# A change to a kernel

A Trainium2 kernel in Tile for eight cores. Each change is traced through the code before it is run; then its result is given, and at the end why.

## The inputs

From the reference program:

~~~python
kernel_name = 'mk_adaln_d2_jaxref_r8_d86b5f'
~~~

The reference program's inputs, by name, type and shape, before any split over the cores:

~~~text
L0_attn_x: bfloat16 [8, 512, 128]
L0_attn_w_qkv: bfloat16 [384, 128]
L0_attn_w_out: bfloat16 [128, 128]
L0_ffn_gate_kernel: bfloat16 [128, 8]
L0_ffn_w0_kernel: bfloat16 [8, 128, 256]
L0_ffn_w1_kernel: bfloat16 [8, 128, 256]
L0_ffn_wo_kernel: bfloat16 [8, 256, 128]
L0_c: bfloat16 [8, 128]
L0_wmod: bfloat16 [128, 768]
L1_attn_ln_g: bfloat16 [128]
L1_attn_ln_b: bfloat16 [128]
L1_attn_W_hidden: bfloat16 [128, 512]
L1_attn_b_hidden: bfloat16 [512]
L1_attn_W_qk: bfloat16 [128, 256]
L1_attn_b_qk: bfloat16 [256]
L1_attn_os_gamma: bfloat16 [2, 256]
L1_attn_os_beta: bfloat16 [2, 256]
L1_attn_W_out: bfloat16 [256, 128]
L1_attn_b_out: bfloat16 [128]
L1_ffn_w1: bfloat16 [8, 128, 512]
L1_ffn_b1: bfloat16 [8, 512]
L1_ffn_w2: bfloat16 [8, 512, 128]
L1_ffn_b2: bfloat16 [8, 128]
L1_c: bfloat16 [8, 128]
L1_wmod: bfloat16 [128, 768]
~~~

## The kernel

This version passes the check below. Parts that the changes do not touch are left out, as marked.

~~~python
import contextlib
import ml_dtypes
import numpy as np
import concourse.bass as bass
from concourse import mybir
F32 = mybir.dt.float32
BF = mybir.dt.bfloat16
I32 = mybir.dt.int32
ALU = mybir.AluOpType
ACTF = mybir.ActivationFunctionType
AX = mybir.AxisListType
ET = mybir.EngineType
PSUM = bass.MemoryType.PSUM
CORES = ("core_a", "core_b", "hbm")
NCORES = 8
S = 512
D = 128
NH = 16
NE = 8
EPS = 1e-5
SHIFT = 73.0
DEN_FLOOR = 1e-37
RD_LIMIT = 1e32
NT = S // 128
CT = 2
W = CT * 128
NCH = NT // CT
def input_shard_spec():
    return {
        "L0_attn_x": (CORES, None, None),
        "L0_c": (CORES, None),
        "L1_c": (CORES, None),
        "L1_ffn_w1": (CORES, None, None),
        "L1_ffn_b1": (CORES, None),
        "L1_ffn_w2": (CORES, None, None),
        "L1_ffn_b2": (CORES, None),
    }
# ... lines 38 to 47 left out
    block = (col[:, None] // 8 == swap[None, :] // 8).astype(np.float32)
# ... lines 49 to 61 left out
def kernel(tc, ins, outs):
# ... lines 63 to 68 left out
    V, A, P, G = nc.vector, nc.scalar, nc.tensor, nc.gpsimd
    with (
        tc.tile_pool(name="cst", bufs=1) as cst,
        tc.tile_pool(name="wk", bufs=3) as wk,
        tc.tile_pool(name="pp", bufs=6) as pp,
        tc.tile_pool(name="sp6", bufs=4) as sp6,
        tc.tile_pool(name="wk2", bufs=2) as wk2,
        tc.tile_pool(name="wk1", bufs=1) as wk1,
        contextlib.ExitStack() as stack,
    ):
        ps0_stack = contextlib.ExitStack()
        ps0 = ps0_stack.enter_context(tc.tile_pool(name="ps0", bufs=1, space=PSUM))
        early = [ps0.tile([128, 512], F32, name="early%d" % i) for i in range(8)]
        def sb(shape, dt, name):
            return cst.tile(shape, dt, name=name)
        def bank(shape, name, dt=F32):
            return psP.tile(shape, dt, name=name, tag="P")
# ... lines 86 to 117 left out
        wh = sb([128, 512], BF, "wh")
# ... lines 119 to 121 left out
        brow = sb([1, 512 + 256 + 512], BF, "brow")
# ... lines 123 to 134 left out
        fw1 = sb([128, 512], BF, "fw1")
# ... lines 136 to 139 left out
        one = sb([1, W], BF, "one")
# ... lines 141 to 154 left out
        def ln_stats(src, nt):
            st = wk.tile([128, nt, 6], F32, name="st", tag="st")
            mv = wk.tile([128, nt, 2], F32, name="mv", tag="mv")
            for i in range(nt):
                V.bn_stats(st[:, i, :], src[:, i, :])
            for i in range(nt):
                V.bn_aggr(mv[:, i, :], st[:, i, :])
            ve = wk.tile([128, nt], F32, name="ve", tag="ve")
            V.tensor_scalar_add(ve[:], mv[:, :, 1], EPS)
            rs = wk.tile([128, nt], F32, name="rs", tag="rs")
            G.tensor_tensor(rs[:], ve[:], neg_half[:, 0:nt], ALU.pow)
            return mv, rs
        def normalize(dst, src, mv, rs, nt):
            for i in range(nt):
                V.tensor_scalar(dst[:, i, :], src[:, i, :], mv[:, i, 0:1], rs[:, i : i + 1], ALU.subtract, ALU.mult)
        def transposes(tp, src, nt):
            for i in range(nt):
                P.transpose(tp[:, i, :], src[:, i, :], ident)
            return tp.rearrange("p t c -> p (t c)")
        def transpose_to(src, nt, name):
            return transposes(bank([128, nt, 128], name, BF)[:], src, nt)
        def mod_cols(ps, l, slots):
            for k, s in enumerate(slots):
                for hl in range(2):
                    P.matmul(
                        ps[:, k : k + 1], wm[:, l, s * D : (s + 1) * D], sc_hl[:, hl, l : l + 1], start=hl == 0, stop=hl == 1
                    )
# ... lines 182 to 191 left out
        def rope(ps, dst, ch):
            rp = wk1.tile([128, 2, W], BF, name="rp", tag="rp")
            V.tensor_mul(rp[:], ps, cs[:, ch])
            V.tensor_add(dst[ch][0:64, 0, :], rp[0:64, 0, :], rp[0:64, 1, :])
            V.tensor_add(dst[ch][64:128, 1, :], rp[64:128, 0, :], rp[64:128, 1, :])
        def project(t, ch, ps):
            for r in range(2):
                P.matmul(ps[:, r, :], wqk_t[:, t, r * 128 : (r + 1) * 128], h1t[ch][:])
            return ps
        def mask_q(ch, j):
            for g in range(4):
                h = 4 * g + j
                V.tensor_scalar_mul(qm[ch][j][:, g, :], qh[ch][:, g // 2, :], heads[:, h : h + 1])
        with tc.manual_schedule(engines={ET.Pool, ET.DVE, ET.PE, ET.Activation}):
            wz_ps, wt_ps, tp0, tp1, k0_ps, q0_ps, k1_ps, kn_ps = early
            c_ps = kn_ps
            def dummies(n):
                for _ in range(n):
                    P.matmul(wz_ps[:, 0:256], wz[:, 0:128], wz[:])
# ... lines 211 to 254 left out
            def two(t):
                return t[:].rearrange("p (r w) -> p r w", r=2)
# ... lines 257 to 267 left out
            rp = wk1.tile([128, 2, W], BF, name="rp", tag="rp")
# ... lines 269 to 273 left out
            A.activation(qh[0][64:128, 0, :], q0_ps[0:64, 0:W], ACTF.Square)
            A.activation(qh[0][0:64, 1, :], q0_ps[64:128, 0:W], ACTF.Square)
            P.matmul(wt_ps[:, 0:128], wq_n[:, 2, :], ident)
            A.copy(wv_t[:], wt_ps[:, 0:128])
            for ch in range(NCH):
                A.activation(kh[ch][64:128, 0, :], kscale[64:128, :], ACTF.Copy, scale=kmax[64:128, :])
                A.activation(kh[ch][0:64, 1, :], kscale[0:64, :], ACTF.Copy, scale=kmax[0:64, :])
            mask_q(0, 0)
            rope(two(k1_ps), kh, 1)
            v_ps = kn_ps[:].rearrange("p (t d) -> p t d", t=NT)
            for t in range(NT):
                P.matmul(v_ps[:, t, :], h1t[t // CT][:, (t % CT) * 128 : (t % CT + 1) * 128], wv_t[:])
            dummies(3)
# ... lines 287 to 293 left out
        ps_stack = contextlib.ExitStack()
        psS = ps_stack.enter_context(tc.tile_pool(name="psS", bufs=3, space=PSUM, reuse_waits="tile"))
        psP = ps_stack.enter_context(tc.tile_pool(name="psP", bufs=2, space=PSUM, reuse_waits="tile"))
        mb = sb([128, 8], F32, "mb")
        wot = sb([128, D], BF, "wot")
        wo_g = [sb([128, 4, D], BF, "wo_g%d" % e) for e in range(0, NE, 2)]
        fw2_g = sb([128, 4, D], BF, "fw2_g")
        wout_g = sb([128, 2, D], BF, "wout_g")
# ... lines 302 to 304 left out
        scb = sb([128, 2, 2, 128], BF, "scb")
        x_mid = [sb([128, CT, D], F32, "x_mid_%d" % ch) for ch in range(NCH)]
        x_2 = [sb([128, CT, D], F32, "x_2_%d" % ch) for ch in range(NCH)]
        x_2p = [sb([128, CT, D], F32, "x_2p_%d" % ch) for ch in range(NCH)]
        x_3 = [sb([128, CT, D], F32, "x_3_%d" % ch) for ch in range(NCH)]
# ... lines 310 to 312 left out
        ot = [sb([128, W], BF, "ot%d" % ch) for ch in range(NCH)]
        h2t = [sb([128, W], BF, "h2t%d" % ch) for ch in range(NCH)]
        hw = [[sb([128, 2, W], BF, "hw%d_%d" % (ch, e)) for e in range(0, NE, 2)] for ch in range(NCH)]
        rd_max = sb([128, NCH], F32, "rd_max")
        rd_t = [sb([128, W], F32, "rd%d" % ch) for ch in range(NCH)]
        wgt = [sb([128, CT, 8], BF, "wgt%d" % ch) for ch in range(NCH)]
        gt = [[sb([128, 2, W], BF, "gt%d_%d" % (ch, e)) for e in range(NE)] for ch in range(NCH)]
        bad = sb([128, NCH], BF, "bad")
        flag = sb([1, 1], I32, "flag")
        def gate_floor(dst, src, tmp, half):
            V.tensor_scalar_max(tmp[0], src, 0.25)
            V.scalar_tensor_tensor(tmp[0], src, -1.0, tmp[0], ALU.mult, ALU.max)
            V.tensor_scalar(tmp[1], src, 0.0, 1.0 if half else 2.0, ALU.is_ge, ALU.mult)
            V.scalar_tensor_tensor(dst, tmp[1], -0.5 if half else -1.0, tmp[0], ALU.add, ALU.mult)
        def prep_cols():
            ps = bank([128, 8], "mb_ps")
            mod_cols(ps, 0, (2, 3, 4))
            mod_cols(ps[:, 3:5], 1, (3, 4))
            for l in range(2):
                P.matmul(ps[:, 5 + l : 6 + l], lnrow[:, l, :], one[:, 0:1])
            V.tensor_copy(mb[:, 0:7], ps[:, 0:7])
            V.tensor_scalar_add(mb[:, 2:3], mb[:, 2:3], 1.0)
            V.tensor_scalar_add(mb[:, 4:5], mb[:, 4:5], 1.0)
            tmp = wk.tile([128, 2], F32, name="gtmp", tag="gtmp")
            gate_floor(mb[:, 0:1], mb[:, 0:1], (tmp[:, 0:1], tmp[:, 1:2]), False)
            wo_s = sb([128, D], BF, "wo_s")
            V.tensor_scalar_mul(wo_s[:], wo_n[:], mb[:, 0:1])
            yield
            ps = bank([128, D], "wot_ps")
            P.matmul(ps[:], wo_s[:], ident)
            V.tensor_copy(wot[:], ps[:])
        def prep_rows():
            V.tensor_copy(scb[:], sc_hl[:].unsqueeze(3).to_broadcast([128, 2, 2, 128]))
            wmr = wm[:].rearrange("p l (s d) -> p l s d", s=6)
            ps = bank([128, 4, D], "mr_ps")
            for hl in range(2):
                P.matmul(ps[:, 0:3, :], scb[:, hl, 1, :], wmr[:, 1, 0:3, :], start=hl == 0, stop=hl == 1)
            yield
            for hl in range(2):
                P.matmul(ps[:, 3, :], scb[:, hl, 1, :], wmr[:, 1, 5, :], start=hl == 0, stop=hl == 1)
            V.tensor_copy(rowp[:, 0, :], ps[:, 0, :])
            V.tensor_scalar_add(rowp[:, 1, :], ps[:, 1, :], 1.0)
            gsrc = sb([128, 3, D], F32, "gsrc")
            gtmp = sb([128, 2, 3, D], F32, "grow_tmp")
            V.tensor_copy(gsrc[:, 0:2, :], ps[:, 2:4, :])
            gate_floor(grow[:, 0:2, :], gsrc[:, 0:2, :], (gtmp[:, 0, 0:2], gtmp[:, 1, 0:2]), False)
            yield
            ps = bank([128, D], "mr_ps2")
            for hl in range(2):
                P.matmul(ps[:], scb[:, hl, 0, :], wmr[:, 0, 5, :], start=hl == 0, stop=hl == 1)
            V.tensor_copy(gsrc[:, 2, :], ps[:])
            gate_floor(grow[:, 2, :], gsrc[:, 2, :], (gtmp[:, 0, 2], gtmp[:, 1, 2]), True)
            for e in range(0, NE * 2, 4):
                G.tensor_mul(wo_g[e // 4][:], wo[:, e : e + 4, :], grow[:, 2:3, :].to_broadcast([128, 4, D]))
            G.tensor_mul(wout_g[:], wout[:], grow[:, 0:1, :].to_broadcast([128, 2, D]))
            G.tensor_mul(gbias[:], bo_r[:], grow[:, 0:2, :])
            G.tensor_mul(fw2_g[:], fw2[:], grow[:, 1:2, :].to_broadcast([128, 4, D]))
        def prep_q(ch):
            ps = project(0, ch, bank([128, 2, W], "q_ps1"))
            rope(ps[:], qh, ch)
            G.tensor_mul(qh[ch][64:128, 0, :], qh[ch][0:64, 0, :], qh[ch][0:64, 0, :])
            G.tensor_mul(qh[ch][0:64, 1, :], qh[ch][64:128, 1, :], qh[ch][64:128, 1, :])
            for j in range(4):
                yield
                mask_q(ch, j)
        def heat(ps, n):
            for _ in range(n):
                P.matmul(ps, wz[:, 0:128], wz[:, 0 : ps.shape[-1]])
        pv = [None] * NCH
        def scores(ch, j, kc):
            sp = psS.tile([128, 4, W], F32, name="sp", tag="S")
            for g in range(4):
                for c in range(4):
                    P.matmul(
                        sp[32 * c : 32 * c + 32, g, :],
                        kh[kc // CT][:, g // 2, (kc % CT) * 128 + 32 * c : (kc % CT) * 128 + 32 * c + 32],
                        qm[ch][j][:, g, :],
                        tile_position=(0, 32 * c),
                    )
            return sp
        def exp(sp):
            pt = pp.tile([128, 4, W], BF, name="pt", tag="pt")
            A.activation(pt[:], sp[:], ACTF.Exp)
            return pt
        def values(ch, j, kc, pt):
            first, last = j == 0 and kc == 0, j == 3 and kc == NT - 1
            if first:
                pv[ch] = bank([128, 2, W], "pv%d" % ch)
                for g in range(4):
                    P.matmul(
                        pv[ch][32 * g : 32 * g + 32, 1, :], one[:, 0:32], tiny[:],
                        start=True, stop=False, tile_position=(0, 32 * g), skip_group_check=True,
                    )
            for n in range(2):
                for g in range(4):
                    wts = vm[j][:, kc, 32 * g : 32 * g + 32] if n == 0 else ones_j[:, j, :]
                    P.matmul(
                        pv[ch][32 * g : 32 * g + 32, n, :], wts, pt[:, g, :],
                        start=False, stop=last, tile_position=(0, 32 * g), skip_group_check=True,
                    )
        def finish_attention(ch):
            rd = rd_t[ch]
            for i in range(CT):
                o = slice(i * 128, (i + 1) * 128)
                V.reciprocal(rd[:, o], pv[ch][:, 1, o])
                V.tensor_mul(ot[ch][:, o], pv[ch][:, 0, o], rd[:, o])
        def check_sums(ch):
            V.reduce_max(rd_max[:, ch : ch + 1], rd_t[ch][:], axis=AX.X)
            V.tensor_scalar(bad[:, ch : ch + 1], rd_max[:, ch : ch + 1], RD_LIMIT, None, ALU.is_gt)
        def l0_front(ch, warm_up=0):
            ts = slice(ch * CT, (ch + 1) * CT)
            op = bank([128, CT, D], "op")
            heat(op[:].rearrange("p t d -> p (t d)"), warm_up)
            for i in range(CT):
                P.matmul(op[:, i, :], ot[ch][:, i * 128 : (i + 1) * 128], wot[:])
            V.tensor_add(x_mid[ch][:], op[:], x_b[:, ts, :])
            mv, rs = ln_stats(x_mid[ch][:], CT)
            yield
            xn = wk.tile([128, CT, D], BF, name="xn2", tag="xn")
            normalize(xn, x_mid[ch][:], mv, rs, CT)
            yield
            tp = bank([128, CT * 64], "tp2")
            heat(tp[:], 2 * warm_up)
            tp = transposes(tp[:].bitcast(BF).rearrange("p (t c) -> p t c", t=CT), xn, CT)
            yield
            V.tensor_scalar(h2t[ch][:], tp, mb[:, 2:3], mb[:, 1:2], ALU.mult, ALU.add)
            yield
            lp = bank([128, 256], "lp")
            heat(lp[:], warm_up // 2)
            lp = lp[:, 0 : CT * NE].rearrange("p (t n) -> p t n", t=CT)
            for i in range(CT):
                P.matmul(lp[:, i, :], h2t[ch][:, i * 128 : (i + 1) * 128], gate_w[:])
            yield
            lg = lg16[:, ts, :]
            V.tensor_copy(lg[:, :, 0:8], lp)
            top = wk.tile([128, CT, 8], F32, name="top", tag="top")
            rep = wk.tile([128, CT, 16], F32, name="rep", tag="rep")
            for i in range(CT):
                V.max(top[:, i, :], lg[:, i, 0:8])
            mid = wk.tile([128, CT], F32, name="mid", tag="mid")
            V.tensor_add(mid[:], top[:, :, 0], top[:, :, 1])
            ex = wk.tile([128, CT, 8], F32, name="ex", tag="ex")
            V.scalar_tensor_tensor(
                ex[:], mid[:].unsqueeze(2).to_broadcast([128, CT, 8]), -0.5, lg[:, :, 0:8], ALU.mult, ALU.add
            )
            V.tensor_copy(mr_vals[:, ts, 0:2], top[:, :, 0:2])
            for i in range(CT):
                V.match_replace(rep[:, i, :], mr_vals[:, ch * CT + i, :], lg[:, i, :], 3.0e38)
            msk = wk.tile([128, CT, 8], F32, name="msk", tag="msk")
            V.tensor_scalar(msk[:], rep[:, :, 0:8], 2.0e38, None, ALU.is_ge)
            yield
            A.activation(ex[:], ex[:], ACTF.Tanh)
            yield
            V.scalar_tensor_tensor(wgt[ch][:], ex[:], 1.0, msk[:], ALU.add, ALU.mult)
        def weigh(ch, small=False, warm_up=0):
            n = 2 if small else 4
            for e0 in range(0, NE, n):
                bc = bank([128, 2, W], "bc") if small else psS.tile([128, 4, W], F32, name="bc", tag="S")
                heat(bc[:, 0, :], warm_up if e0 == 0 else 0)
                for e in range(n):
                    for i in range(CT):
                        P.matmul(
                            bc[:, e, i * 128 : (i + 1) * 128],
                            wgt[ch][:, i, e0 + e : e0 + e + 1].to_broadcast([128, 128]),
                            ident,
                        )
                for e in range(0, n, 2):
                    V.tensor_mul(
                        hw[ch][(e0 + e) // 2][:], bc[:, e : e + 2, :],
                        h2t[ch][:].unsqueeze(1).to_broadcast([128, 2, W]),
                    )
                yield
        ab_t, s_t, yp_t = {}, {}, {}
        def hid(ch, e, warm_up=0):
            ab = psS.tile([128, 2, 512], F32, name="ab", tag="S")
            heat(ab[:, 0, 0:256], warm_up)
            for c in range(2):
                P.matmul(ab[:, 0, c * W : (c + 1) * W], w0[:, e, c * 128 : (c + 1) * 128], h2t[ch][:])
            for c in range(2):
                P.matmul(ab[:, 1, c * W : (c + 1) * W], w1[:, e, c * 128 : (c + 1) * 128], hw[ch][e // 2][:, e % 2, :])
            ab_t[ch, e] = ab
        def act(ch, e, copy=False):
            ab = ab_t.pop((ch, e))
            s = sp6.tile([128, 2 * W], BF, name="s", tag="s")
            A.activation(s[:], ab[:, 0, :], ACTF.Silu)
            b = ab[:, 1, :]
            if copy:
                bs = sp6.tile([128, 2 * W], BF, name="bs", tag="bs")
                A.copy(bs[:], b)
                b = bs[:]
            s_t[ch, e] = s[:], b, copy
        def mul(ch, e):
            s, b, copy = s_t.pop((ch, e))
            (G if copy else V).tensor_mul(gt[ch][e][:].rearrange("p c w -> p (c w)"), s, b)
        def down(ch, e):
            if e == 0:
                yp_t[ch] = bank([128, CT, D], "yp")
            for c in range(2):
                for i in range(CT):
                    P.matmul(
                        yp_t[ch][:, i, :], gt[ch][e][:, c, i * 128 : (i + 1) * 128], wo_g[e // 2][:, 2 * (e % 2) + c, :],
                        start=e == 0 and c == 0 and i == 0, stop=e == NE - 1 and c == 1, skip_group_check=True,
                    )
            if e == NE - 1:
                V.tensor_add(x_2[ch][:], yp_t[ch][:], x_mid[ch][:])
        def experts_loop(ch):
            for e0 in (0, 4):
                hx = wk1.tile([128, 4, W], BF, name="ex_hw", tag="ex_hw")
                gx = wk1.tile([128, 4, 2 * W], BF, name="ex_gx", tag="ex_gx")
                for e in (0, 2):
                    V.tensor_copy(hx[:, e : e + 2, :], hw[ch][(e0 + e) // 2][:])
                with tc.For_i(0, 4) as e:
                    ab = psS.tile([128, 2, 512], F32, name="ex_ab", tag="S")
                    for k, (w, h) in enumerate(((w0, h2t[ch][:]), (w1, hx[:, bass.ds(e, 1), :].squeeze(1)))):
                        for c in range(2):
                            P.matmul(
                                ab[:, k, c * W : (c + 1) * W],
                                w[:, bass.ds(e + e0, 1), c * 128 : (c + 1) * 128].squeeze(1), h,
                            )
                    s = wk1.tile([128, 512], BF, name="ex_s1", tag="ex_s1")
                    A.activation(s[:], ab[:, 0, :], ACTF.Silu)
                    V.tensor_mul(gx[:, bass.ds(e, 1), :].squeeze(1), s[:], ab[:, 1, :])
                for e in range(4):
                    V.tensor_copy(gt[ch][e0 + e][:].rearrange("p c w -> p (c w)"), gx[:, e, :])
        def exact_attention():
            on = cst.tile([128, NT, D], BF, name="ex_on")
            qx = cst.tile([128, NT, 2, 128], BF, name="ex_qx")
            kx = cst.tile([128, 2, S], BF, name="ex_kx")
            for ch in range(NCH):
                for i in range(CT):
                    V.tensor_copy(qx[:, ch * CT + i, :, :], qh[ch][:, :, i * 128 : (i + 1) * 128])
                V.tensor_copy(kx[:, :, ch * W : (ch + 1) * W], kh[ch][:])
            V.tensor_add(vd[:], vm[0][:], vm[1][:])
            for j in (2, 3):
                V.tensor_add(vd[:], vd[:], vm[j][:])
            with tc.For_i(0, 2) as hf, tc.For_i(0, 8) as h8, tc.For_i(0, NT) as t:
                cols = bass.ds(hf * 64 + h8 * 8, 8)
                q1 = wk1.tile([128, 128], BF, name="ex_q", tag="ex_q")
                V.tensor_scalar_mul(
                    q1[:], qx[:, bass.ds(t, 1), bass.ds(hf, 1), :].squeeze(1).squeeze(1), heads[:, bass.ds(hf * 8 + h8, 1)]
                )
                sp = psS.tile([128, 1024], F32, name="ex_s", tag="S")
                P.matmul(sp[:, 0:S], q1[:], kx[:, bass.ds(hf, 1), :].squeeze(1))
                mx = wk.tile([128, 1], F32, name="ex_mx", tag="ex_mx")
                V.reduce_max(mx[:], sp[:, 0:S], axis=AX.X)
                V.tensor_scalar_mul(mx[:], mx[:], -1.0)
                pe = wk1.tile([128, NT, 128], BF, name="ex_p", tag="ex_p")
                den = wk.tile([128, 1], F32, name="ex_den", tag="ex_den")
                A.activation(
                    pe[:].rearrange("p t c -> p (t c)"), sp[:, 0:S], ACTF.Exp, bias=mx[:], accum_out=den[:]
                )
                tp = transpose_to(pe, NT, "ex_t")
                pT = wk1.tile([128, S], BF, name="ex_pT", tag="ex_pT")
                V.tensor_copy(pT[:], tp)
                os = bank([128, 8], "ex_o")
                for kc in range(NT):
                    P.matmul(os[:], pT[:, kc * 128 : (kc + 1) * 128], vd[:, kc, cols], start=kc == 0, stop=kc == NT - 1)
                V.reciprocal(den[:], den[:])
                V.tensor_scalar_mul(on[:, bass.ds(t, 1), cols].squeeze(1), os[:], den[:])
            for ch in range(NCH):
                V.tensor_copy(ot[ch][:], transpose_to(on[:, ch * CT : (ch + 1) * CT, :], CT, "ex_ot"))
        def l1_front(ch, warm_up=4):
            mv, rs = ln_stats(x_2[ch][:], CT)
            hh = wk.tile([128, CT, D], F32, name="hh", tag="hh")
            for i in range(CT):
                V.scalar_tensor_tensor(
                    hh[:, i, :], x_2[ch][:, i, :], mv[:, i, 0:1], rowp[:, 1, :], ALU.subtract, ALU.mult
                )
            yield
            for i in range(CT):
                V.scalar_tensor_tensor(hh[:, i, :], hh[:, i, :], rs[:, i : i + 1], rowp[:, 0, :], ALU.mult, ALU.add)
            mv, rs = ln_stats(hh, CT)
            yield
            xn = wk.tile([128, CT, D], BF, name="xn4", tag="xn")
            normalize(xn, hh, mv, rs, CT)
            qp = psS.tile([128, 2, CT, 256], F32, name="qp", tag="S")[:, 0]
            hp = psS.tile([128, 4, W], F32, name="hp", tag="S")
            heat(qp[:, 0, :], warm_up)
            for i in range(CT):
                P.matmul(
                    qp[:, i, :], one[:, 0:128], brow[:, 512:768], start=i == 0, stop=False, skip_group_check=True
                )
            for c in range(4):
                P.matmul(
                    hp[:, c, :], brow[:, c * 128 : (c + 1) * 128], one[:, 0:W],
                    start=c % 2 == 0, stop=False, skip_group_check=True,
                )
            tp = transpose_to(xn, CT, "tp4")
            yield
            n4t = wk2.tile([128, W], BF, name="n4t", tag="n4t")
            V.tensor_scalar(n4t[:], tp, mb[:, 5:6], mb[:, 6:7], ALU.mult, ALU.add)
            for i in range(CT):
                P.matmul(
                    qp[:, i, :], n4t[:, i * 128 : (i + 1) * 128], wqk[:], start=False, stop=True, skip_group_check=True
                )
            for c in range(4):
                P.matmul(
                    hp[:, c, :], wh[:, c * 128 : (c + 1) * 128], n4t[:], start=False, stop=True, skip_group_check=True
                )
            qs = wk2.tile([128, CT, 256], BF, name="qs", tag="qs")
            A.activation(qs[:], qp, ACTF.Silu)
            hs = wk2.tile([128, 4, W], BF, name="hs", tag="hs")
            A.activation(hs[:], hp[:], ACTF.Silu)
            yield
            for i in range(CT):
                V.tensor_mul(q_all[ch][i][:], qs[:, i : i + 1, :].to_broadcast([128, 2, 256]), osg[:])
            for i in range(CT):
                V.tensor_add(q_all[ch][i][:], q_all[ch][i][:], osb[:])
            yield
            V.tensor_mul(u_all[ch][:], hs[:, 0:2, :], hs[:, 2:4, :])
            hr = wk2.tile([128, CT, D], F32, name="hr", tag="hr")
            G.tensor_mul(hr[:], hh[:], grow[:, 0:1, :].to_broadcast([128, CT, D]))
            G.tensor_add(hr[:], hr[:], gbias[:, 0:1, :].to_broadcast([128, CT, D]))
            G.tensor_add(x_2p[ch][:], hr[:], x_2[ch][:])
        def run(gen):
            for _ in gen:
                pass
        def advance(gen):
            next(gen, None)
        with tc.manual_schedule(engines={ET.PE, ET.Activation}):
            steps = [(ch, j, kc) for ch in range(NCH) for j in range(4) for kc in range(NT)]
            per = 4 * NT
            prep = {}
            pc, pr, pq, fr, wg = prep_cols(), prep_rows(), prep_q(1), l0_front(0), weigh(0, small=True)
            for i, gens in {
                3: [pq], 6: [pq], 7: [pc], 9: [pr], 10: [pr, pq], 11: [pc], 13: [pr], per: [pq], per + 4: [pq],
                per + 2: [fr], per + 3: [fr], per + 5: [fr, fr], per + 6: [fr, fr], per + 9: [fr, fr], per + 10: [wg],
                per + 11: [wg], per + 12: [wg], per + 13: [wg],
            }.items():
                prep[i] = gens
            ahead = 3
            sp = {i: scores(*steps[i]) for i in range(ahead)}
            for i, (ch, j, kc) in enumerate(steps):
                pt = exp(sp.pop(i))
                if i + ahead < len(steps):
                    sp[i + ahead] = scores(*steps[i + ahead])
                if i == len(steps) - 1:
                    for g in (pc, pr, pq, fr, wg):
                        run(g)
                    A.activation(warm[:, 1:2], warm[:, 0:1], ACTF.Silu)
                    hid(0, 0)
                values(ch, j, kc, pt)
                if (i + 1) % per == 0:
                    finish_attention(ch)
                if i + 1 == per:
                    check_sums(ch)
                for g in prep.get(i, ()):
                    advance(g)
        with tc.manual_schedule(engines={ET.PE, ET.Activation, ET.Pool, ET.DVE}):
            f = l0_front(1, warm_up=5)
            hid(0, 1)
            hid(0, 2)
            act(0, 0, copy=True)
            mul(0, 0)
            act(0, 1)
            act(0, 2, copy=True)
            mul(0, 2)
            check_sums(1)
            hid(0, 3, 2)
            advance(f)
            act(0, 3)
            mul(0, 1)
            hid(0, 4, 2)
            act(0, 4, copy=True)
            advance(f)
            advance(f)
            mul(0, 4)
            mul(0, 3)
            advance(f)
            hid(0, 5)
            act(0, 5)
            advance(f)
            fl_ps = bank([1, 1], "fl_ps")
            for ch in range(NCH):
                P.matmul(fl_ps[:], ones_col[:], bad[:, ch : ch + 1], start=ch == 0, stop=ch == NCH - 1)
            hid(0, 6, 3)
            mul(0, 5)
            advance(f)
            advance(f)
            act(0, 6, copy=True)
            mul(0, 6)
            run(f)
            hid(0, 7, 4)
            act(0, 7)
            V.tensor_copy(flag[:], fl_ps[:])
            redo = nc.values_load(
                flag[0:1, 0:1], engines=[ET.Pool, ET.Activation, ET.PE, ET.DVE, ET.SP], min_val=0, max_val=256
            )
            mul(0, 7)
        with tc.If(redo != 0, preferred_fallthrough_block=False):
            exact_attention()
            run(l0_front(0))
            run(weigh(0))
            experts_loop(0)
            run(l0_front(1))
        with tc.manual_schedule(engines={ET.PE, ET.Activation, ET.Pool, ET.DVE}):
            run(weigh(1, warm_up=4))
            f = l1_front(0)
            hid(1, 0)
            act(1, 0)
            for e in range(4):
                down(0, e)
            hid(1, 1)
            act(1, 1, copy=True)
            for e in range(4, NE - 1):
                down(0, e)
            hid(1, 2)
            act(1, 2, copy=True)
            mul(1, 0)
            mul(1, 1)
            mul(1, 2)
            down(0, NE - 1)
            hid(1, 3)
            act(1, 3)
            advance(f)
            mul(1, 3)
            down(1, 0)
            hid(1, 4)
            act(1, 4)
            hid(1, 5)
            act(1, 5)
            mul(1, 4)
            down(1, 1)
            hid(1, 6)
            act(1, 6)
            mul(1, 5)
            down(1, 2)
            hid(1, 7)
            act(1, 7)
            mul(1, 6)
            down(1, 3)
            down(1, 4)
            mul(1, 7)
            advance(f)
            down(1, 5)
            down(1, 6)
            down(1, 7)
            f1 = l1_front(1, warm_up=6)
            advance(f1)
            advance(f)
            advance(f1)
            advance(f)
            advance(f1)
            advance(f1)
            advance(f1)
            run(f)
            run(f1)
            A.activation(warm[:, 2:3], warm[:, 1:2], ACTF.Exp)
            sim = psS.tile([128, 2, 512], F32, name="sim", tag="S")
            for dc in range(2):
                for t in range(NT):
                    P.matmul(
                        sim[:, dc, 0:256], q_all[t // CT][t % CT][:, 0, dc * 128 : (dc + 1) * 128], q_all[t // CT][t % CT][:, 1, :],
                        start=t == 0, stop=t == NT - 1,
                    )
            mx = wk.tile([128, 2], F32, name="mx")
            V.reduce_max(mx[:], sim[:, :, 0:256], axis=AX.X)
            V.tensor_scalar_mul(mx[:], mx[:], -1.0 / S)
            es = wk1.tile([128, 2, 256], F32, name="es")
            zs = wk.tile([128, 2], F32, name="zs")
            for dc in range(2):
                A.activation(
                    es[:, dc, :], sim[:, dc, 0:256], ACTF.Exp, scale=1.0 / S, bias=mx[:, dc : dc + 1],
                    accum_out=zs[:, dc : dc + 1],
                )
            A.activation(warm[:, 3:4], warm[:, 2:3], ACTF.Gelu_apprx_tanh)
            rz = wk.tile([128, 2], F32, name="rz")
            V.reciprocal(rz[:], zs[:])
            wout_r = sb([128, 2, D], BF, "wout_r")
            for dc in range(2):
                V.tensor_scalar(
                    wout_r[:, dc, :], wout_g[:, dc, :], zs[:, dc : dc + 1], rz[:, dc : dc + 1], ALU.mult, ALU.mult
                )
            ps_stack.close()
            psT = stack.enter_context(tc.tile_pool(name="psT", bufs=4, space=PSUM, reuse_waits="tile"))
            every = [sb([128, NCORES, W], BF, "every%d" % ch) for ch in range(NCH)]
            out_v = out.rearrange("r (p t) d -> p r (t d)", t=NT)
            def l1_tail(ch):
                ts = slice(ch * CT, (ch + 1) * CT)
                op = psT.tile([128, CT, D], F32, name="op2", tag="T")
                for i in range(CT):
                    for c in range(2):
                        o = i * 128
                        P.matmul(op[:, i, :], u_all[ch][:, c, o : o + 128], wout_r[:, c, :], start=c == 0, stop=c == 1)
                V.tensor_add(x_3[ch][:], op[:], x_2p[ch][:])
                mv, rs = ln_stats(x_3[ch][:], CT)
                yield
                xr = wk2.tile([128, CT, D], F32, name="xr", tag="xr")
                G.tensor_add(xr[:], x_3[ch][:], gbias[:, 1:2, :].to_broadcast([128, CT, D]))
                xn = wk.tile([128, CT, D], BF, name="xn5", tag="xn")
                normalize(xn, x_3[ch][:], mv, rs, CT)
                fp = [psT.tile([128, 2, W], F32, name="fp%d" % k, tag="F") for k in range(2)]
                heat(fp[0][:, 0, :], 8)
                for c in range(4):
                    P.matmul(
                        fp[c // 2][:, c % 2, :], brow[:, 768 + c * 128 : 768 + (c + 1) * 128], one[:, 0:W],
                        start=c % 2 == 0, stop=False, skip_group_check=True,
                    )
                yield
                tp = psT.tile([128, CT, 128], BF, name="tp5", tag="T")
                tp = transposes(tp[:], xn, CT)
                h5t = wk2.tile([128, W], BF, name="h5t", tag="n4t")
                V.tensor_scalar(h5t[:], tp, mb[:, 4:5], mb[:, 3:4], ALU.mult, ALU.add)
                yield
                ge = [wk.tile([128, 2, W], BF, name="ge%d" % k, tag="ge%d" % k) for k in range(2)]
                for c in range(4):
                    P.matmul(
                        fp[c // 2][:, c % 2, :], fw1[:, c * 128 : (c + 1) * 128], h5t[:],
                        start=False, stop=True, skip_group_check=True,
                    )
                    if c % 2:
                        A.activation(ge[c // 2][:], fp[c // 2][:], ACTF.Gelu_apprx_tanh)
                yield
                yp = psT.tile([128, CT, D], F32, name="yp2", tag="T")
                for c in range(4):
                    for i in range(CT):
                        P.matmul(
                            yp[:, i, :], ge[c // 2][:, c % 2, i * 128 : (i + 1) * 128], fw2_g[:, c, :],
                            start=c == 0 and i == 0, stop=c == 3, skip_group_check=True,
                        )
                V.tensor_add(res[ch][:].rearrange("p (t d) -> p t d", t=CT), yp[:], xr[:])
            tails = [l1_tail(ch) for ch in range(NCH)]
            for k in (0, 1, 0, 0, 1, 0, 1, 1, 0, 1):
                advance(tails[k])
        with tc.collective(replica_groups=[list(range(NCORES))], shared_outs=[e[:] for e in every], sems=NCH) as cc:
            incs = []
# ... lines 839 to 848 left out
~~~

## The check

Each version is built for the chip and then run in the instruction-level simulator with its race detector on. The run must end, and the outputs must be finite and agree with the reference within bounds. A version can fail by a data race, a semaphore race, a deadlock, NaN or inf, wrong values, a read of memory that it has not written, or a refusal by the build. The simulator fills memory that was never written with NaN and refuses most reads of bytes that still belong to an earlier tile. Tile gives a tile its slot at its first write; tiles of one tag take their slots in the order in which the code first writes them, while other ready work may be reordered; a deadlock over slots is found when the kernel is built.

## Change 1, to the kernel above

~~~diff
--- before.py
+++ after.py
@@ -294,7 +294,7 @@
         ps_stack = contextlib.ExitStack()
         psS = ps_stack.enter_context(tc.tile_pool(name="psS", bufs=3, space=PSUM, reuse_waits="tile"))
         psP = ps_stack.enter_context(tc.tile_pool(name="psP", bufs=2, space=PSUM, reuse_waits="tile"))
-        mb = sb([128, 8], F32, "mb")
+        mb = sb([128, 16], F32, "mb")
         wot = sb([128, D], BF, "wot")
         wo_g = [sb([128, 4, D], BF, "wo_g%d" % e) for e in range(0, NE, 2)]
         fw2_g = sb([128, 4, D], BF, "fw2_g")
@@ -325,12 +325,15 @@
             V.tensor_scalar(tmp[1], src, 0.0, 1.0 if half else 2.0, ALU.is_ge, ALU.mult)
             V.scalar_tensor_tensor(dst, tmp[1], -0.5 if half else -1.0, tmp[0], ALU.add, ALU.mult)
         def prep_cols():
-            ps = bank([128, 8], "mb_ps")
+            ps = bank([128, 16], "mb_ps")
             mod_cols(ps, 0, (2, 3, 4))
             mod_cols(ps[:, 3:5], 1, (3, 4))
             for l in range(2):
                 P.matmul(ps[:, 5 + l : 6 + l], lnrow[:, l, :], one[:, 0:1])
-            V.tensor_copy(mb[:, 0:7], ps[:, 0:7])
+            for k in range(8):
+                o = k * 128 if k < 4 else 768 + (k - 4) * 128
+                P.matmul(ps[:, 7 + k : 8 + k], brow[:, o : o + 128], one[:, 0:1])
+            V.tensor_copy(mb[:, 0:15], ps[:, 0:15])
             V.tensor_scalar_add(mb[:, 2:3], mb[:, 2:3], 1.0)
             V.tensor_scalar_add(mb[:, 4:5], mb[:, 4:5], 1.0)
             tmp = wk.tile([128, 2], F32, name="gtmp", tag="gtmp")
@@ -419,7 +422,7 @@
         def check_sums(ch):
             V.reduce_max(rd_max[:, ch : ch + 1], rd_t[ch][:], axis=AX.X)
             V.tensor_scalar(bad[:, ch : ch + 1], rd_max[:, ch : ch + 1], RD_LIMIT, None, ALU.is_gt)
-        def l0_front(ch, warm_up=0):
+        def l0_front(ch, acts=False, warm_up=0):
             ts = slice(ch * CT, (ch + 1) * CT)
             op = bank([128, CT, D], "op")
             heat(op[:].rearrange("p t d -> p (t d)"), warm_up)
@@ -435,7 +438,10 @@
             heat(tp[:], 2 * warm_up)
             tp = transposes(tp[:].bitcast(BF).rearrange("p (t c) -> p t c", t=CT), xn, CT)
             yield
-            V.tensor_scalar(h2t[ch][:], tp, mb[:, 2:3], mb[:, 1:2], ALU.mult, ALU.add)
+            if acts:
+                A.activation(h2t[ch][:], tp, ACTF.Identity, scale=mb[:, 2:3], bias=mb[:, 1:2])
+            else:
+                V.tensor_scalar(h2t[ch][:], tp, mb[:, 2:3], mb[:, 1:2], ALU.mult, ALU.add)
             yield
             lp = bank([128, 256], "lp")
             heat(lp[:], warm_up // 2)
@@ -464,7 +470,7 @@
             A.activation(ex[:], ex[:], ACTF.Tanh)
             yield
             V.scalar_tensor_tensor(wgt[ch][:], ex[:], 1.0, msk[:], ALU.add, ALU.mult)
-        def weigh(ch, small=False, warm_up=0):
+        def weigh(ch, small=False, acts=False, warm_up=0):
             n = 2 if small else 4
             for e0 in range(0, NE, n):
                 bc = bank([128, 2, W], "bc") if small else psS.tile([128, 4, W], F32, name="bc", tag="S")
@@ -477,8 +483,13 @@
                             ident,
                         )
                 for e in range(0, n, 2):
+                    src = bc[:, e : e + 2, :]
+                    if acts and e0:
+                        bcs = sp6.tile([128, 2, W], BF, name="bcs", tag="bs")
+                        A.copy(bcs[:], src)
+                        src = bcs[:]
                     V.tensor_mul(
-                        hw[ch][(e0 + e) // 2][:], bc[:, e : e + 2, :],
+                        hw[ch][(e0 + e) // 2][:], src,
                         h2t[ch][:].unsqueeze(1).to_broadcast([128, 2, W]),
                     )
                 yield
@@ -500,21 +511,21 @@
                 bs = sp6.tile([128, 2 * W], BF, name="bs", tag="bs")
                 A.copy(bs[:], b)
                 b = bs[:]
-            s_t[ch, e] = s[:], b, copy
-        def mul(ch, e):
-            s, b, copy = s_t.pop((ch, e))
-            (G if copy else V).tensor_mul(gt[ch][e][:].rearrange("p c w -> p (c w)"), s, b)
-        def down(ch, e):
-            if e == 0:
+            s_t[ch, e] = s[:], b
+        def mul(ch, e, eng=V):
+            s, b = s_t.pop((ch, e))
+            eng.tensor_mul(gt[ch][e][:].rearrange("p c w -> p (c w)"), s, b)
+        def down(ch, e, first=False, last=False):
+            if first and ch not in yp_t:
                 yp_t[ch] = bank([128, CT, D], "yp")
             for c in range(2):
                 for i in range(CT):
                     P.matmul(
                         yp_t[ch][:, i, :], gt[ch][e][:, c, i * 128 : (i + 1) * 128], wo_g[e // 2][:, 2 * (e % 2) + c, :],
-                        start=e == 0 and c == 0 and i == 0, stop=e == NE - 1 and c == 1, skip_group_check=True,
+                        start=first and c == 0 and i == 0, stop=last and c == 1, skip_group_check=True,
                     )
-            if e == NE - 1:
-                V.tensor_add(x_2[ch][:], yp_t[ch][:], x_mid[ch][:])
+        def add_experts(ch):
+            V.tensor_add(x_2[ch][:], yp_t[ch][:], x_mid[ch][:])
         def experts_loop(ch):
             for e0 in (0, 4):
                 hx = wk1.tile([128, 4, W], BF, name="ex_hw", tag="ex_hw")
@@ -592,11 +603,6 @@
                 P.matmul(
                     qp[:, i, :], one[:, 0:128], brow[:, 512:768], start=i == 0, stop=False, skip_group_check=True
                 )
-            for c in range(4):
-                P.matmul(
-                    hp[:, c, :], brow[:, c * 128 : (c + 1) * 128], one[:, 0:W],
-                    start=c % 2 == 0, stop=False, skip_group_check=True,
-                )
             tp = transpose_to(xn, CT, "tp4")
             yield
             n4t = wk2.tile([128, W], BF, name="n4t", tag="n4t")
@@ -606,13 +612,12 @@
                     qp[:, i, :], n4t[:, i * 128 : (i + 1) * 128], wqk[:], start=False, stop=True, skip_group_check=True
                 )
             for c in range(4):
-                P.matmul(
-                    hp[:, c, :], wh[:, c * 128 : (c + 1) * 128], n4t[:], start=False, stop=True, skip_group_check=True
-                )
+                P.matmul(hp[:, c, :], wh[:, c * 128 : (c + 1) * 128], n4t[:])
             qs = wk2.tile([128, CT, 256], BF, name="qs", tag="qs")
             A.activation(qs[:], qp, ACTF.Silu)
             hs = wk2.tile([128, 4, W], BF, name="hs", tag="hs")
-            A.activation(hs[:], hp[:], ACTF.Silu)
+            for c in range(4):
+                A.activation(hs[:, c, :], hp[:, c, :], ACTF.Silu, bias=mb[:, 7 + c : 8 + c])
             yield
             for i in range(CT):
                 V.tensor_mul(q_all[ch][i][:], qs[:, i : i + 1, :].to_broadcast([128, 2, 256]), osg[:])
@@ -636,7 +641,7 @@
             pc, pr, pq, fr, wg = prep_cols(), prep_rows(), prep_q(1), l0_front(0), weigh(0, small=True)
             for i, gens in {
                 3: [pq], 6: [pq], 7: [pc], 9: [pr], 10: [pr, pq], 11: [pc], 13: [pr], per: [pq], per + 4: [pq],
-                per + 2: [fr], per + 3: [fr], per + 5: [fr, fr], per + 6: [fr, fr], per + 9: [fr, fr], per + 10: [wg],
+                per + 2: [fr], per + 3: [fr], per + 5: [fr, fr], per + 7: [fr, fr], per + 10: [fr, fr, wg],
                 per + 11: [wg], per + 12: [wg], per + 13: [wg],
             }.items():
                 prep[i] = gens
@@ -647,8 +652,6 @@
                 if i + ahead < len(steps):
                     sp[i + ahead] = scores(*steps[i + ahead])
                 if i == len(steps) - 1:
-                    for g in (pc, pr, pq, fr, wg):
-                        run(g)
                     A.activation(warm[:, 1:2], warm[:, 0:1], ACTF.Silu)
                     hid(0, 0)
                 values(ch, j, kc, pt)
@@ -659,104 +662,109 @@
                 for g in prep.get(i, ()):
                     advance(g)
         with tc.manual_schedule(engines={ET.PE, ET.Activation, ET.Pool, ET.DVE}):
-            f = l0_front(1, warm_up=5)
+            f = l0_front(1, acts=True, warm_up=4)
             hid(0, 1)
             hid(0, 2)
             act(0, 0, copy=True)
-            mul(0, 0)
-            act(0, 1)
+            mul(0, 0, G)
+            act(0, 1, copy=True)
             act(0, 2, copy=True)
-            mul(0, 2)
+            mul(0, 2, G)
+            hid(0, 3)
             check_sums(1)
-            hid(0, 3, 2)
-            advance(f)
-            act(0, 3)
+            advance(f)
+            hid(0, 4)
+            act(0, 3, copy=True)
             mul(0, 1)
-            hid(0, 4, 2)
+            mul(0, 3)
+            down(0, 0, first=True)
+            hid(0, 5)
             act(0, 4, copy=True)
-            advance(f)
-            advance(f)
-            mul(0, 4)
-            mul(0, 3)
-            advance(f)
-            hid(0, 5)
-            act(0, 5)
+            down(0, 2)
+            down(0, 1)
             advance(f)
             fl_ps = bank([1, 1], "fl_ps")
             for ch in range(NCH):
                 P.matmul(fl_ps[:], ones_col[:], bad[:, ch : ch + 1], start=ch == 0, stop=ch == NCH - 1)
-            hid(0, 6, 3)
-            mul(0, 5)
-            advance(f)
-            advance(f)
-            act(0, 6, copy=True)
-            mul(0, 6)
-            run(f)
-            hid(0, 7, 4)
-            act(0, 7)
             V.tensor_copy(flag[:], fl_ps[:])
+            advance(f)
+            mul(0, 4, G)
+            advance(f)
+            act(0, 5, copy=True)
+            hid(0, 6)
+            advance(f)
+            down(0, 3)
+            hid(0, 7)
             redo = nc.values_load(
                 flag[0:1, 0:1], engines=[ET.Pool, ET.Activation, ET.PE, ET.DVE, ET.SP], min_val=0, max_val=256
             )
+            mul(0, 5)
+            advance(f)
+            act(0, 6)
+            advance(f)
+            act(0, 7, copy=True)
+            mul(0, 6)
+            run(f)
             mul(0, 7)
+            for e in (4, 5, 6, 7):
+                down(0, e, last=e == 7)
         with tc.If(redo != 0, preferred_fallthrough_block=False):
             exact_attention()
             run(l0_front(0))
             run(weigh(0))
             experts_loop(0)
             run(l0_front(1))
+            for e in range(NE):
+                down(0, e, first=e == 0, last=e == NE - 1)
         with tc.manual_schedule(engines={ET.PE, ET.Activation, ET.Pool, ET.DVE}):
-            run(weigh(1, warm_up=4))
+            run(weigh(1, acts=True))
             f = l1_front(0)
+            add_experts(0)
             hid(1, 0)
-            act(1, 0)
-            for e in range(4):
-                down(0, e)
+            act(1, 0, copy=True)
+            mul(1, 0, G)
             hid(1, 1)
             act(1, 1, copy=True)
-            for e in range(4, NE - 1):
-                down(0, e)
+            mul(1, 1)
             hid(1, 2)
             act(1, 2, copy=True)
-            mul(1, 0)
-            mul(1, 1)
-            mul(1, 2)
-            down(0, NE - 1)
+            mul(1, 2, G)
+            advance(f)
             hid(1, 3)
-            act(1, 3)
-            advance(f)
+            act(1, 3, copy=True)
+            down(1, 0, first=True)
             mul(1, 3)
-            down(1, 0)
             hid(1, 4)
-            act(1, 4)
+            down(1, 1)
+            act(1, 4, copy=True)
+            mul(1, 4)
             hid(1, 5)
-            act(1, 5)
-            mul(1, 4)
-            down(1, 1)
+            down(1, 3)
+            act(1, 5, copy=True)
+            mul(1, 5)
+            advance(f)
             hid(1, 6)
+            down(1, 2)
             act(1, 6)
-            mul(1, 5)
-            down(1, 2)
+            mul(1, 6)
             hid(1, 7)
+            down(1, 4)
             act(1, 7)
-            mul(1, 6)
-            down(1, 3)
-            down(1, 4)
             mul(1, 7)
-            advance(f)
-            down(1, 5)
-            down(1, 6)
-            down(1, 7)
-            f1 = l1_front(1, warm_up=6)
+            for e in (5, 6, 7):
+                down(1, e, last=e == 7)
+            add_experts(1)
+            f1 = l1_front(1, warm_up=4)
             advance(f1)
             advance(f)
             advance(f1)
             advance(f)
             advance(f1)
             advance(f1)
+            advance(f)
             advance(f1)
+            run(f1)
             run(f)
-            run(f1)
             A.activation(warm[:, 2:3], warm[:, 1:2], ACTF.Exp)
             sim = psS.tile([128, 2, 512], F32, name="sim", tag="S")
             for dc in range(2):
@@ -790,6 +798,8 @@
             def l1_tail(ch):
                 ts = slice(ch * CT, (ch + 1) * CT)
                 op = psT.tile([128, CT, D], F32, name="op2", tag="T")
+                if ch == 0:
+                    heat(op[:].rearrange("p t d -> p (t d)"), 12)
                 for i in range(CT):
                     for c in range(2):
                         o = i * 128
@@ -801,27 +811,19 @@
                 G.tensor_add(xr[:], x_3[ch][:], gbias[:, 1:2, :].to_broadcast([128, CT, D]))
                 xn = wk.tile([128, CT, D], BF, name="xn5", tag="xn")
                 normalize(xn, x_3[ch][:], mv, rs, CT)
-                fp = [psT.tile([128, 2, W], F32, name="fp%d" % k, tag="F") for k in range(2)]
-                heat(fp[0][:, 0, :], 8)
-                for c in range(4):
-                    P.matmul(
-                        fp[c // 2][:, c % 2, :], brow[:, 768 + c * 128 : 768 + (c + 1) * 128], one[:, 0:W],
-                        start=c % 2 == 0, stop=False, skip_group_check=True,
-                    )
                 yield
                 tp = psT.tile([128, CT, 128], BF, name="tp5", tag="T")
                 tp = transposes(tp[:], xn, CT)
                 h5t = wk2.tile([128, W], BF, name="h5t", tag="n4t")
                 V.tensor_scalar(h5t[:], tp, mb[:, 4:5], mb[:, 3:4], ALU.mult, ALU.add)
                 yield
+                fp = [psT.tile([128, 2, W], F32, name="fp%d" % k, tag="F") for k in range(2)]
                 ge = [wk.tile([128, 2, W], BF, name="ge%d" % k, tag="ge%d" % k) for k in range(2)]
                 for c in range(4):
-                    P.matmul(
-                        fp[c // 2][:, c % 2, :], fw1[:, c * 128 : (c + 1) * 128], h5t[:],
-                        start=False, stop=True, skip_group_check=True,
+                    P.matmul(fp[c // 2][:, c % 2, :], fw1[:, c * 128 : (c + 1) * 128], h5t[:])
+                    A.activation(
+                        ge[c // 2][:, c % 2, :], fp[c // 2][:, c % 2, :], ACTF.Gelu_apprx_tanh, bias=mb[:, 11 + c : 12 + c]
                     )
-                    if c % 2:
-                        A.activation(ge[c // 2][:], fp[c // 2][:], ACTF.Gelu_apprx_tanh)
                 yield
                 yp = psT.tile([128, CT, D], F32, name="yp2", tag="T")
                 for c in range(4):
~~~

### Trace

1. Hunks in order.
 - `mb` grows to [128,16] and `mb_ps` to [128,16]. Eight K=1 matmuls write columns 7..14, and the copy widens to 0:15.
 - `l0_front` gains `acts` (h2t on Activation). `weigh` gains `acts` (a copy into tag "bs").
 - `mul` takes an engine. `down` takes first/last flags. `add_experts` is split off.
 - `l1_front` loses the bias matmuls into hp, whose first write moves one segment later. Its Silu runs per chunk with a bias.
 - The prep table shifts, and the final `run(g)` loop goes.
 - Block 1 is reordered: `down(0, e)` comes before the If, and the flag load comes earlier.
 - The If repeats `down(0, e)`. Block 3 is reordered.
 - `l1_tail`: heat into op2, fp first written after tp5, Gelu per chunk with a bias.

2. `mb_ps` columns. `mod_cols` fills 0..2 and 3..4, and lnrow fills 5..6. For k=0, o=0 goes to column 7; k=3, o=384 to column 10; k=4, o=768 to column 11; k=7, o=1152 to column 14. brow ends at 1280 = 1152+128. All 15 copied columns are written. Does each start clear an earlier column? The Trainium skill on PSUM says that a first matmul clears bits over the bank and not data. Each earlier column is already a finished group, so its data stands.

3. Bias meaning. `hp[:, c, :]` has the wh column on partitions, and `mb[:, 7 + c : 8 + c]` holds brow[c*128 + p]. The removed term was `brow[:, c * 128 : (c + 1) * 128]` times one, the same value. For fp, column 11+c holds brow[768 + c*128 + p]. The values match, provided that `one` holds ones; its writer is left out, but its earlier uses are the same.

4. hp without accumulation. Four matmuls with default flags, two chunks per 2 KiB bank: chunk 1's start clears bits, and chunk 0's data remains. In the tail, PE writes `fp[0][:, 1]` while Activation may be reading `fp[0][:, 0]` in the same bank. Is that a collision? Tile serializes two engines on one bank within a tensor, so PE waits for the Gelu of c=0; nothing after it on Activation is needed for that wait.

5. Generators after `run(g)` goes.
 - prep_cols: 2 segments, advanced at 7 and 11.
 - prep_rows: 3 segments, at 9, 10 and 13.
 - prep_q: 5 segments, at 3, 6, 10, 16 and 20. The last mask, j=3, is at 20, and its first scores (step 28) are issued at i=25.
 - l0_front: 8 segments, at 18, 19, 21 twice, 23 twice and 26 twice.
 - weigh: 4 segments, at 26, 27, 28 and 29.
 At 26 the order is [fr, fr, wg], so wgt is written before wg reads it. `hid(0, 0)` at i=31 follows all of them.

6. Block 1, tag S, three slots. ab0, ab1, ab2 are written. hid 3 needs ab0, freed by act(0,0), whose Silu and copy are both on Activation. hid 4 needs ab1, and hid 5 needs ab2; both acts have copy=True and precede. hid 6 needs ab3, with act(0,3) earlier; hid 7 needs ab4, with act(0,4) earlier. ab6 is not copied and is freed by `mul(0, 6)` on Vector. Its act stands before that mul, and the next S user comes after. No cycle.

7. Tag P, two slots. Write order is op, yp0, fl_ps, tp2, lp. yp0 stays live from `down(0, 0, first=True)` to `add_experts(0)`, so fl_ps, tp2 and lp share one slot. fl_ps needs op read by the x_mid add, which is early on Vector. tp2 needs the flag copy; Vector reaches it after mul(0,1), mul(0,3) and normalize, none of which needs tp2. lp needs h2t, which Activation issues before act(0,5). PE's down(0,2) and down(0,1) before fl_ps need Pool's mul(0,2) and Vector's mul(0,1). Both were issued earlier, and on Pool only the two muls precede the pow. The chain ends.

8. Legality of Pool multiplies. Pool cannot read PSUM. `mul(0, 0, G)`, `mul(0, 2, G)`, `mul(0, 4, G)`, `mul(1, 0, G)` and `mul(1, 2, G)` all follow an act with copy=True, so b is the SBUF tile bs. The uncopied ones, (0,6), (1,6) and (1,7), use the default V.

9. sp6 slots, four per tag. s4 to s7 take the slots that mul(0,0) and mul(0,2) on Pool and mul(0,1) and mul(0,3) on Vector free. All stand earlier. bs order is 0,1,2,3,4,5,7, then two bcs from `weigh(1, acts=True)`, which reuse freed slots; every mul of chunk 0 is issued before. bcs is 512 bf16 per partition, the same bytes as bs. wgt is bf16, and the broadcast through ident is exact, so the bf16 copy loses nothing.

10. yp accumulation. Order for ch 0 is 0,2,1,3,4..7: start falls only on e=0, c=0, i=0. The i=1 half finds clear bits and overwrites, and the rest add. For ch 1 the order is 0,1,3,2,4,5,6,7. Each expert appears once, and last is 7.

11. The If branch. `if first and ch not in yp_t` keeps the same tile, so the repeat restarts yp0 with a new start, and `add_experts(0)` afterwards reads either version. Does yp0 starve the branch? `exact_attention` uses ex_t, read into pT, then ex_o, read by the on scaling. ex_o's first write already needs pT, so one slot serves. l0_front's op, tp2 and lp are also successive, each drained before the next is written. gt[0] is rewritten by `experts_loop` before the repeat.

12. Block 3, tag S: bc0, bc1, then ab0..ab7. ab1 needs bc0 (Vector), ab2 needs bc1 (Activation copies), ab3 needs ab0 (act copy), and so on. PE's down(1,0) needs Pool's mul(1,0), first on Pool. down(1,3) needs Vector's mul(1,3), behind f's first segment, which needs only x_2[0]. down(1,2) needs Pool's mul(1,2), issued before f's pow. yp1 takes a P slot once yp0 is added or from lp's slot, and tp4 uses the other.

13. l1_front segments: six each. f advances twice early, then 3, 4, 5 and run; f1 advances 1..5 and run. S order is qp0, hp0, qp1, hp1. hp1 needs qp0, freed by qs in f's fourth segment, earlier on Activation. n4t, qs, hs and hr have two slots for two chunks. mv and rs have three and at most three are live.

14. Activation operands. Identity takes scale and bias columns from mb in SBUF and reads bf16 PSUM, which ScalarE may do; the affine is scale times input plus bias, the same formula. h2t is in SBUF.

15. Tail. Five segments each, advanced five times each. T takes op2, tp5, yp2 per chunk in four slots; F takes four tiles in four slots. The heat is op2's first write, is 256 wide, and the real matmuls overwrite it by start. The bank it inherits from psS or psP is guarded by the pool's close and reuse waits, as for any first write.

16. Weighing. No fault was found. The riskiest new access is the long-lived yp0 in the two-slot pool across the If. It closes by `if first and ch not in yp_t` together with the one-at-a-time use of `bank` in the branch. The remaining doubt is how the builder handles that slot across the loops. The forecast is a pass.

Verdict before the run: it passes the check (chance of passing: 84 in 100).

### Result

The version deadlocked.

~~~text
concourse.bass_interp.DeadlockException: Deadlock detected!
Tile ex_t_1716 (needed by I-1670, BassTileLoopBlock from kernel.py::559) is waiting for a slot of tag 'P' of pool 'psP' (bufs=2); only 1 of that tag's slots is held (by yp_1536), but this control-flow block can't start until as many are free as its body uses.
If the tiles on a line above must be live at the same time, raise bufs= for their tag or give some of them another tag.
Core 0, ins I-1731, InstMatmult from kernel.py::172 deadlocked waiting for instruction I-1729, InstTensorScalarPtr from kernel.py::582 to complete in instruction I-1731
Core 0, ins I-1731, InstMatmult from kernel.py::172 deadlocked waiting for instruction I-1724, InstMatmult from kernel.py::580 to start in instruction I-1731
Core 0, ins I-1732, InstMatmult from kernel.py::172 deadlocked waiting for instruction I-1729, InstTensorScalarPtr from kernel.py::582 to complete in instruction I-1732
Core 0, ins I-1732, InstMatmult from kernel.py::172 deadlocked waiting for instruction I-1731, InstMatmult from kernel.py::172 to start in instruction I-1732
Core 0, ins I-1732, InstMatmult from kernel.py::172 deadlocked waiting for instruction I-1724, InstMatmult from kernel.py::580 to start in instruction I-1732
Core 0, ins I-1733, InstTensorCopy from kernel.py::584 deadlocked waiting for instruction I-1731, InstMatmult from kernel.py::172 to complete in instruction I-1733
Core 0, ins I-1733, InstTensorCopy from kernel.py::584 deadlocked waiting for instruction I-1732, InstMatmult from kernel.py::172 to complete in instruction I-1733
Core 0, ins I-1733, InstTensorCopy from kernel.py::584 deadlocked waiting for instruction I-1724, InstMatmult from kernel.py::580 to start in instruction I-1733
Core 0, ins I-1735, InstMatmult from kernel.py::172 deadlocked waiting for instr
~~~

## Trying a fix

The message names `ex_t_1716`, needed by loop block I-1670, with `yp_1536` holding one of two `psP` slots. The block can start only when as many slots are free as its body uses. The body takes two tag P tiles, `ex_t` through `transpose_to` and `ex_o` through `bank`. Moving `down(0, 0, first=True)` before the If keeps yp live until `add_experts(0)`, after it, so one slot is free and two are asked. Step 11's reuse in turn does not meet that demand. The I-1731 to I-1733 lines are the transposes and copy behind the loop; the last line is cut. Since psS fills 3 x 2 banks and psP 2, all eight are taken and bufs cannot grow. A repair must ask one P slot. Tag S has room, as `ex_s` uses one of three; `experts_loop` uses no P tile.

~~~diff
--- before.py
+++ after.py
@@ -576,5 +576,5 @@
                 pT = wk1.tile([128, S], BF, name="ex_pT", tag="ex_pT")
                 V.tensor_copy(pT[:], tp)
-                os = bank([128, 8], "ex_o")
+                os = psS.tile([128, 8], F32, name="ex_o", tag="S")
                 for kc in range(NT):
                     P.matmul(os[:], pT[:, kc * 128 : (kc + 1) * 128], vd[:, kc, cols], start=kc == 0, stop=kc == NT - 1)
~~~

The loop body now asks one P slot, which is free beside yp, and two of three S slots. Every ab of chunk 0 has its last reader before the If, so S is free there. `ex_o` is 32 bytes per partition inside a 4 KiB slot. Outside the loop, `ex_ot`, op, tp2 and lp follow each other through one P slot. The remaining risk is a slot demand in the rest of the arm or a fault in block 3 that the deadlock hid. Chance of passing: 84 in 100.

The patched version passed the check.

The run confirms that the loop block can start beside yp; the patched version was not run on a chip. The patch cures the fault and keeps the whole change, giving up one spare S slot in the loop. "A repair must ask one P slot" is too strong: taking yp off tag P would also leave two free, though that is untested. Moving `ex_t` to tag S in place of `ex_o` would also leave one P tile in the loop body. Whether the check's inputs enter the branch is not shown.

## Why change 1 failed

The rule that decides the case comes from the message: a control-flow block "can't start until as many are free as its body uses". The read that would free yp stands after the If that contains the loop, so waiting cannot help. The earlier kernel had the same loop body, and was protected because its first `down` with e=0, and so yp, came after the If.

On a chip. The build stops while the instructions are being ordered, so no program exists and nothing reaches a chip.

The trace in hindsight. Step 11 went wrong. It asked the right question, "Does yp0 starve the branch?", and closed it with "ex_o's first write already needs pT, so one slot serves." That assumed that tiles which follow each other in a loop body ask for only one free slot when the block starts. Counting two tiles in the body and one live across it would have shown three against `bufs=2`.

Step 16 named this place as the riskiest, repeated the "one-at-a-time use of `bank`" as its closure, and noted the doubt about the slot "across the loops" without counting. Step 7 rightly found yp long-lived, but its "The chain ends" covers only the code before the If. A recount of the generator segments in steps 5 and 13 and of the "bs" slots in step 9 agrees with the code.

To carry over. When a change makes a tile live across a `For_i` whose body does not use it, with or without a conditional around the loop, add that tile to every tile of its tag used in the loop body and compare the sum with `bufs`. Tiles used one after another in the body still count separately.
